# A change to a kernel

A Trainium2 kernel in raw Bass. Each change is traced through the code before it is run; then its result is given, and at the end why.

## The inputs

From the reference program:

~~~python
kernel_name = 'mk_prb_d1_jaxref_r8_4c99b2'
~~~

The reference program's inputs, by name, type and shape:

~~~text
L0_attn_x: float32 [8, 512, 128]
L0_attn_ln_w: float32 [128]
L0_attn_ln_b: float32 [128]
L0_attn_uv_w: float32 [640, 128]
L0_attn_uv_b: float32 [640]
L0_attn_gamma: float32 [2, 128]
L0_attn_beta: float32 [2, 128]
L0_attn_w: float32 [127]
L0_attn_o_w: float32 [128, 256]
L0_attn_o_b: float32 [128]
L0_ffn_W_router: float32 [128, 8]
L0_ffn_W_up: float32 [8, 128, 512]
L0_ffn_W_down: float32 [8, 512, 128]
L0_ffn_W_sh_up: float32 [128, 512]
L0_ffn_W_sh_down: float32 [512, 128]
~~~

## The kernel

This version passes the check below. Parts that the changes do not touch are left out, as marked.

~~~python
from contextlib import ExitStack
import numpy as np
import concourse.bass as bass
from concourse import mybir
from concourse.bass import ds
F32 = mybir.dt.float32
F32R = mybir.dt.float32r
I32 = mybir.dt.int32
ALU = mybir.AluOpType
ACT = mybir.ActivationFunctionType
AX = mybir.AxisListType
P = 128
B, T, D = 8, 512, 128
NT = B * T // P
TB = T // P
EU = 256
S = 128
HALF = S // 2
NE, H, TOPK = 8, 512, 2
HC = H // P
WREL = 127
EPS = 1e-5
START = 1
SLOT_TILES = TOPK * NT + NE
X0, ROW_W = 2, D + 4
SENT_W = D + 2
FIRST = 4
ROUNDS = 1 + NE
SPARE = 1 + TOPK * NT * P
RESULT_ROWS = SPARE + SLOT_TILES * P + NT * P
BIAS_W = T + (TB - 1) * P
UVC = 768
BASE, BSW = 512, 640
C_ID, C_LT, C_REV, C_ORDER, C_ROW = 0, 128, 256, 384, 392
C_COS = C_ROW + SLOT_TILES
C_SIN = C_COS + T
C_W = C_SIN + T
def shape_constants():
# ... lines 39 to 42 left out
    c[:, C_ORDER:C_ORDER + NE] = NE - np.arange(NE)
    c[:, C_ROW:C_ROW + SLOT_TILES] = SPARE + np.arange(P)[:, None] + P * np.arange(SLOT_TILES)[None, :]
    part = np.arange(HALF, dtype=np.float32) / np.float32(HALF)
    inv = np.power(10000.0, part.astype(np.float64)).astype(np.float32)
    angle = (np.arange(T, dtype=np.float32)[None, :] * inv[:, None]).astype(np.float64)
    c[:, C_COS:C_COS + T] = np.concatenate([np.cos(angle), np.cos(angle)])
    c[:, C_SIN:C_SIN + T] = np.concatenate([-np.sin(angle), np.sin(angle)])
    return c
def build(nc, x, ln_w, ln_b, uv_w, uv_b, gamma, beta, w, o_w, o_b,
# ... lines 52 to 54 left out
    slots_in = nc.dram_tensor("slots_in", (SLOT_TILES * P, ROW_W), F32).ap()
    results = nc.dram_tensor("results", (RESULT_ROWS, D), F32).ap()
    by_distance = nc.dram_tensor("by_distance", (1, 2 * T), F32).ap()
    slots_in_v = slots_in.rearrange("(s p) d -> p s d", p=P)
    results_v = results[1:SPARE].rearrange("(k n p) d -> p k n d", k=TOPK, p=P)
    with ExitStack() as ctx:
        def sb(name, shape, dt=F32):
            return ctx.enter_context(nc.sbuf_tensor(name, shape, dt))
        def bank(name):
            return ctx.enter_context(nc.psum_tensor(name, [P, 512], F32))
        def sem(name):
            return ctx.enter_context(nc.semaphore(name))
        uvw_hi, uvw_lo = sb("uvw_hi", [P, UVC], F32R), sb("uvw_lo", [P, UVC], F32R)
        ow = sb("ow", [P, 2 * D])
        shup_hi, shup_lo = sb("shup_hi", [P, H], F32R), sb("shup_lo", [P, H], F32R)
        shdn = sb("shdn", [P, HC, D])
        wup_hi, wup_lo = sb("wup_hi", [P, NE, H], F32R), sb("wup_lo", [P, NE, H], F32R)
        wdn = sb("wdn", [P, NE, HC, D])
        x_all = sb("x_all", [P, NT, D])
        xs2 = sb("xs2", [P, TB, D])
        x2_hi, x2_lo = sb("x2_hi", [P, T], F32R), sb("x2_lo", [P, T], F32R)
        x1_hi, x1_lo = sb("x1_hi", [P, T], F32R), sb("x1_lo", [P, T], F32R)
        v = sb("v", [P, TB, EU])
        qk_hi, qk_lo = sb("qk_hi", [P, 2, T], F32R), sb("qk_lo", [P, 2, T], F32R)
        g = sb("g", [P, 2, T])
        kern = sb("kern", [P, TB, T])
        cos_sin = sb("cos_sin", [P, 2, T])
        base_qk = sb("base_qk", [P, 2, 2, T])
        bias_t = sb("bias_t", [P, BIAS_W])
        cst = sb("cst", [P, C_COS])
        ident, below = cst[:, C_ID:C_ID + P], cst[:, C_LT:C_LT + P]
        ones = sb("ones", [P, P])
        zeros = sb("zeros", [P, ROW_W])
        w_sb = sb("w_sb", [1, WREL])
        N_ROWS = NT * ROW_W
        work = sb("work", [P, N_ROWS + 7680])
        def cut(at, shape):
            n = int(np.prod(shape))
            v = work[:, at:at + n]
            names = "abcd"[:len(shape)]
            return v.rearrange(f"p ({' '.join(names)}) -> p {' '.join(names)}", **dict(zip(names, shape)))
        xs1 = cut(0, (NT, ROW_W))
        silu_b, ut, vf = [cut(N_ROWS + k * 1024, (2, T)) for k in range(3)]
        vf = cut(N_ROWS + 2048, (TB, EU))
        rot1, rot2, sh = [cut(N_ROWS + k * 1024, (2, T)) for k in range(3, 6)]
        out_t = cut(N_ROWS + 6144, (T,))
        stage = cut(N_ROWS + 6656, (2, H))
        early = wdn[:, :, :, :].rearrange("p e c d -> p (e c d)")
        def early_cut(at, shape):
            n = int(np.prod(shape))
            names = "abcd"[:len(shape)]
            return early[:, at:at + n].rearrange(f"p ({' '.join(names)}) -> p {' '.join(names)}", **dict(zip(names, shape)))
        others, first, second, chosen, prod, place = [early_cut(k * NT * NE, (NT, NE)) for k in range(6)]
        best = early_cut(1536, (TOPK, NT))
        after = early_cut(1600, (SLOT_TILES, NE))
        sums = early_cut(2176, (2, 16 + NT, NE))
        route_xt = early_cut(2944, (TB, D)), early_cut(3456, (TB, D))
        dist_row = early[0:1, 0:2 * T]
        st = early_cut(1024, (NT, 6))
        uv_raw, ow_raw = early_cut(2944, (6, P)), early_cut(2944 + 768, (2, P))
        lnb_row, uv_lnb = early_cut(1216, (P,)), early_cut(2176, (4, P))
        spare_g = g[:, :, :].rearrange("p t d -> p (t d)")
        uvt_v, lnb_bc = spare_g[:, 0:EU], spare_g[:, EU:EU + P]
        hid, hid_t = cut(9344, (2, H)), cut(10368, (2, H))
        slot_y = cut(11392, (4, D))
        sx_hi, sx_lo = sb("sx_hi", [P, 2 * P], F32R), sb("sx_lo", [P, 2 * P], F32R)
        half = [w[:, :, :].rearrange("p e h -> p (e h)").bitcast(F32).rearrange("p (b k t d) -> p b k t d", b=B // 2, k=TOPK, t=TB)
                for w in (wup_hi, wup_lo)]
        picked = [half[b * 2 // B][:, b % (B // 2)] for b in range(B)]
        slot_x = sb("slot_x", [P, 2, 2, ROW_W])
        row_sum, spare_row = sb("row_sum", [P, 8, 2]), sb("spare_row", [P, 2])
        dest = sb("dest", [P, 8], I32)
        mean_s, mean_d, var_s = sb("mean_s", [P, NT]), sb("mean_d", [P, NT]), sb("var_s", [P, NT])
        neg_mean, minus_half = sb("neg_mean", [P, NT]), sb("minus_half", [P, 2, NT])
        inv, per_var = sb("inv", [P, 2, NT]), sb("per_var", [P, NT])
        inv1, inv2 = inv[:, 0], inv[:, 1]
        lnw_c, lnb_c, ob_c = sb("lnw_c", [P, 1]), sb("lnb_c", [P, 1]), sb("ob_c", [P, 1])
        uvb_c, uvbias = sb("uvb_c", [P, 4]), sb("uvbias", [P, 4])
        vb_bc = sb("vb_bc", [P, EU])
        gam, gam_sw = sb("gam", [P, 2]), sb("gam_sw", [P, 2])
        bet, bet_sw = sb("bet", [P, 2]), sb("bet_sw", [P, 2])
        wr = sb("wr", [P, NE])
        probs = sb("probs", [P, NT, NE])
        denom = sb("denom", [P, NT])
        weight = sb("weight", [P, TOPK, NT])
        slot_f = sb("slot_f", [P, TOPK, NT])
        slot_i = sb("slot_i", [P, TOPK, NT], I32)
        tiles_i = sb("tiles_i", [P, NE], I32)
        tiles_n = sb("tiles_n", [P, NE], I32)
        ends = sb("ends", [P, 2, 4 + NE])
        starts = sb("starts", [P, NE])
        owner_f = sb("owner_f", [P, SLOT_TILES])
        owner = sb("owner", [P, SLOT_TILES], I32)
        banks = [bank(f"bank{i}") for i in range(8)]
        ld = {n: sem(f"ld_{n}") for n in
              ("ident", "cst", "lnw", "lnb", "lnb_c", "cols", "turn_cols", "wr", "ob", "wide", "cos_sin", "uv", "ow", "x0", "x1", "x2", "x3", "w", "dist", "bias")}
        ld_w = [sem(f"ld_w{i}") for i in range(ROUNDS)]
        ld_wdn = sem("ld_wdn")
        zero_filled, tokens_sent = sem("zero_filled"), sem("tokens_sent")
        zeros_set = sem("zeros_set")
        pads_set, dist_made, bias_turned = sem("pads_set"), sem("dist_made"), sem("bias_turned")
        bias_kept = sem("bias_kept")
        uv_turned, uv_copied, uv_bias_mm = sem("uv_turned"), sem("uv_copied"), sem("uv_bias_mm")
        vb_made, lnb_made, uvb_parts, uvb_made = sem("vb_made"), sem("lnb_made"), sem("uvb_parts"), sem("uvb_made")
        uvw_made, ow_turned, ow_made, silu_loaded = sem("uvw_made"), sem("ow_turned"), sem("ow_made"), sem("silu_loaded")
        w_hi_made, w_lo_made = sem("w_hi_made"), sem("w_lo_made")
        var_made, inv_made = sem("var_made"), sem("inv_made")
        stat_chain, route_chain = sem("stat_chain"), sem("route_chain")
        rx_copied, logits_made, probs_made = (
            sem("rx_copied"), sem("logits_made"), sem("probs_made"))
        chosen_made, counted = sem("chosen_made"), sem("counted")
        slots_made, routed = sem("slots_made"), sem("routed")
        xs2_made, xs1_made = sem("xs2_made"), sem("xs1_made")
        ring_ready = sem("ring_ready")
        x2_hi_made, x2_lo_made, x1_hi_made, x1_lo_made = sem("x2_hi_made"), sem("x2_lo_made"), sem("x1_hi_made"), sem("x1_lo_made")
        silu_b_made, ut_made, v_biased, v_made = sem("silu_b_made"), sem("ut_made"), sem("v_biased"), sem("v_made")
        base_made, rot1_made, rot2_made, qk_made, qk_hi_made, qk_lo_made = (
            sem("base_made"), sem("rot1_made"), sem("rot2_made"), sem("qk_made"), sem("qk_hi_made"), sem("qk_lo_made"))
        kern_biased, kern_made, av_done = sem("kern_biased"), sem("kern_made"), sem("av_done")
        g_made = sem("g_made")
        sh_relu, sh_made, shdn_done = sem("sh_relu"), sem("sh_made"), sem("shdn_done")
        ld_shdn = sem("ld_shdn")
        out_acc, out_t_made, rows_added, mixed = (
            sem("out_acc"), sem("out_t_made"), sem("rows_added"), sem("mixed"))
        ld_slots = [sem("ld_slots0"), sem("ld_slots1")]
        row_summed, dest_parts, dest_made, returning = sem("row_summed"), sem("dest_parts"), sem("dest_made"), sem("returning")
        returned = [sem(f"returned{i}") for i in range(4)]
        sx_turned, sx_hi_made, sx_lo_made, up_done, relu_done, hid_turned, hid_t_made, dn_done, y_made = (
            sem("sx_turned"), sem("sx_hi_made"), sem("sx_lo_made"), sem("up_done"), sem("relu_done"),
            sem("hid_turned"), sem("hid_t_made"), sem("dn_done"), sem("y_made"))
        sending = sem("sending")
        fetched = [sem(f"fetched{i}") for i in range(B)]
        half_sum, sum_made, stored = sem("half_sum"), sem("sum_made"), sem("stored")
        block = ctx.enter_context(nc.Block())
        def part_of(half, r):
            chunks = "p (c d) -> p c d"
            hi = half == "hi"
            if r == 0:
                return (shup_hi if hi else shup_lo)[:, :].rearrange(chunks, c=HC)
            return (wup_hi if hi else wup_lo)[:, r - 1, :].rearrange(chunks, c=HC)
        def staged(r):
            return stage[:, r % 2, :].rearrange("p (c d) -> p c d", c=HC)
        LAST = B - 1
        RING = [("x2", 0), ("base", 0), ("bsw", 0), ("x1", 0), ("rt", 0)]
        for b in range(B):
            up, gates = [("sh0", b), ("sh1", b)], [("u0", b), ("u1", b)]
            RING += [("v0", b), ("v1", b)] + (up + gates if b > 0 else gates + up)
            RING += [("rt", 4)] if b == 1 else []
            RING += [("qk0", b), ("qk1", b)]
            RING += [("rt", 5)] if b == 1 else []
            RING += [("qk2", b), ("qk3", b)]
            RING += [("sh2", b), ("sh3", b)]
            RING += [("rt", 1)] if b == 0 else []
            RING += [("fin", b - 1)] if 0 < b < LAST else []
            if b < B - 1:
                RING += [("x2", b + 1)]
                RING += [("rt", 6)] if b == 1 else []
                RING += [("base", b + 1), ("bsw", b + 1)]
                RING += [("rt", 2)] if b == 0 else [("rt", 7)] if b == 1 else []
                RING += [("x1", b + 1)]
                RING += [("rt", 3)] if b == 0 else []
            if b >= LAST - 1:
                RING += [("fin", b)]
        AT = {slot: n for n, slot in enumerate(RING)}
        def ring(name, b):
            return banks[AT[name, b] % 4]
        def ready(name, b):
            return AT[name, b] + 1
        P_AV, P_OUT, P_ROUTE = banks[4:6], banks[6], banks[7]
        P_SX, P_UP, P_HT, P_Y = (banks[0], banks[7]), banks[1:3], banks[3:5], banks[5:7]
        LAG_UP, LAG_HT, LAG_DN, LAG_BACK = 1, 3, 4, 5
        STEPS = SLOT_TILES + LAG_BACK
        UNROLL = 8
        class Tile:
            def __init__(self, looped, const):
                self.looped, self.const = looped, const
            def back(self, lag):
                return Tile(self.looped, self.const - lag)
            def plus(self, k, by=1):
                k += by * self.const
                return k if isinstance(self.looped, int) else self.looped * by + k
            def is_at_least(self, n):
                return not isinstance(self.looped, int) or self.const >= n
            def exists(self):
                return not isinstance(self.looped, int) or 0 <= self.const < SLOT_TILES
        def sequence_turns(eng, turn):
            for b in range(LAST):
                turn(b, b == 0, False, b)
        def expert_steps(eng, step, load=None):
            def several(turn, first, last=STEPS):
                at = Tile(turn, first)
                ids = load(at) if load else [None] * UNROLL
                for j in range(min(UNROLL, last - first)):
                    step(at.back(-j), j, ids[j])
            several(0, 0)
            with eng.Fori(0, SLOT_TILES // UNROLL - 1) as i:
                several(i * UNROLL, UNROLL)
            several(0, SLOT_TILES)
        def fetch(eng, b, k):
            eng.dma_start(picked[b][:, k], results_v[:, k, b * TB:(b + 1) * TB, :]).then_inc(fetched[b], 16)
        @block.sync
        def _(sp):
            def load_rows(c, a, z):
                sp.dma_start(x_all[:, a:z, :], x_v[:, a:z, :]).then_inc(ld[f"x{c}"], 16)
            sp.dma_start(w_sb[:, :], w.rearrange("(a n) -> a n", a=1)).then_inc(ld["w"], 16)
            load_rows(0, 0, FIRST)
            load_rows(1, FIRST, 12)
            for dst, dst_sw, src in ((gam, gam_sw, gamma), (bet, bet_sw, beta)):
                for to, of in ((dst[:, :], src), (dst_sw[0:HALF, :], src[:, HALF:S]), (dst_sw[HALF:S, :], src[:, 0:HALF])):
                    sp.dma_start(to, of.rearrange("a s -> s a"), allow_slow_non_contiguous=True).then_inc(ld["turn_cols"], 16)
            sp.dma_start(vb_bc[:, :], uv_b[EU:2 * EU].rearrange("(a e) -> a e", a=1).broadcast_to([P, EU])).then_inc(ld["wide"], 16)
            sp.wait_ge(ld["dist"], 16)
            sp.dma_start(bias_t[:, :], bass.AP(by_distance.tensor, by_distance.offset, [[1, P], [1, BIAS_W]])).then_inc(ld["bias"], 16)
            sp.dma_start(cos_sin[:, :, :], consts[:, C_COS:C_W].rearrange("p (a t) -> p a t", a=2)).then_inc(ld["cos_sin"], 16)
            load_rows(2, 12, 20)
            sp.dma_start(wr[:, :], w_router, allow_slow_non_contiguous=True).then_inc(ld["wr"], 16)
            load_rows(3, 20, NT)
            sp.dma_start(ob_c[:, :], o_b.rearrange("(p a) -> p a", a=1), allow_slow_non_contiguous=True).then_inc(ld["ob"], 16)
            sp.dma_start(shdn[:, :, :], w_sh_down.rearrange("(c p) d -> p c d", p=P)).then_inc(ld_shdn, 16)
            def load_up(r):
                if r >= 2:
                    sp.wait_ge(w_lo_made, r - 1)
                sp.dma_start(stage[:, r % 2, :], w_up[r - 1]).then_inc(ld_w[r], 16)
            load_up(1)
            load_up(2)
            sp.wait_ge(zeros_set, 1)
            sp.dma_start(slots_in_v, zeros[:, :].unsqueeze(1).broadcast_to([P, SLOT_TILES, ROW_W])).then_inc(zero_filled, 16)
            for r in range(3, ROUNDS):
                load_up(r)
            sp.wait_ge(routed, 1)
            for e in range(0, NE, 2):
                sp.dma_start(wdn[:, e:e + 2], w_down[e:e + 2].rearrange("e (c p) d -> p e c d", p=P)).then_inc(ld_wdn, 16)
            sp.wait_ge(tokens_sent, 16 * TOPK * NT)
            n_pairs = SLOT_TILES // 4
            def load_group(at, h):
                sp.dma_start(slot_x[:, h], slots_in_v[:, at, :]).then_inc(ld_slots[h], 16)
            for h in range(2):
                load_group(slice(2 * h, 2 * h + 2), h)
            with sp.Fori(0, n_pairs - 1) as i:
                for h in range(2):
                    sp.wait_ge(sx_turned, i * 4 + (2 * h + 2))
                    sp.wait_ge(dest_made, i * 4 + (2 * h + 2))
                    load_group(ds(i * 4 + (2 * h + 4), 2), h)
            for r in range(4):
                sp.wait_ge(returned[r], 16 * n_pairs)
            for b in range(B):
                fetch(sp, b, 0)
                fetch(sp, b, 1)
            for b in range(B):
                sp.wait_ge(sum_made, b + 1)
                if b == LAST:
                    sp.wait_ge(mixed, START + B)
                sp.dma_start(out_v[:, b * TB:(b + 1) * TB, :], x_all[:, b * TB:(b + 1) * TB, :]).then_inc(stored, 16)
            sp.wait_ge(stored, B * 16)
        @block.scalar
        def _(act):
            for s in (base_made, out_t_made, sh_relu, sh_made, silu_b_made, ut_made, v_made):
                act.sem_inc(s, START)
            def cols(dst, src):
                act.dma_start(dst, src, allow_slow_non_contiguous=True).then_inc(ld["cols"], 16)
            act.dma_start(ident, consts[:, C_ID:C_ID + P]).then_inc(ld["ident"], 16)
            act.dma_start(uv_raw[:, 0:5, :], uv_w.rearrange("(c p) h -> p c h", p=P)).then_inc(ld["uv"], 16)
            act.dma_start(uv_raw[0:HALF, 5, :], uv_w[2 * EU + HALF:2 * EU + S]).then_inc(ld["uv"], 16)
            act.dma_start(uv_raw[HALF:S, 5, :], uv_w[2 * EU:2 * EU + HALF]).then_inc(ld["uv"], 16)
            as_col = "(p a) -> p a"
            act.dma_start(lnw_c[:, :], ln_w.rearrange(as_col, a=1), allow_slow_non_contiguous=True).then_inc(ld["lnw"], 16)
            act.dma_start(lnb_row, ln_b.rearrange("(a h) -> a h", a=1).broadcast_to([P, D])).then_inc(ld["lnb"], 16)
            cols(uvb_c[:, 0:2], uv_b[0:EU].rearrange("(a p) -> p a", p=P))
            cols(uvb_c[:, 2:3], uv_b[2 * EU:2 * EU + S].rearrange(as_col, a=1))
            cols(uvb_c[0:HALF, 3:4], uv_b[2 * EU + HALF:2 * EU + S].rearrange(as_col, a=1))
            cols(uvb_c[HALF:S, 3:4], uv_b[2 * EU:2 * EU + HALF].rearrange(as_col, a=1))
            act.wait_ge(dist_made, 1)
            act.dma_start(by_distance, dist_row[:, :]).then_inc(ld["dist"], 16)
            act.dma_start(lnb_c[:, :], ln_b.rearrange(as_col, a=1), allow_slow_non_contiguous=True).then_inc(ld["lnb_c"], 16)
            act.dma_start(ow_raw, o_w.rearrange("p (c e) -> p c e", c=2)).then_inc(ld["ow"], 16)
            act.dma_start(stage[:, 0, :], w_sh_up).then_inc(ld_w[0], 16)
            act.dma_start(cst[:, C_LT:C_COS], consts[:, C_LT:C_COS]).then_inc(ld["cst"], 16)
            act.wait_ge(zeros_set, 1)
            act.activation(silu_b[:, 0, 0:1], zeros[:, 0:1], ACT.Silu).then_inc(silu_loaded, 1)
            def turned_weights():
                act.wait_ge(uv_turned, 1)
                act.wait_ge(ld["lnw"], 16)
                act.activation(uvw_hi[:, 0:512], banks[4][:, :], ACT.Copy, scale=lnw_c[:, :]).then_inc(uv_copied, 1)
                act.activation(uvw_hi[:, 512:UVC], banks[5][:, 0:UVC - 512], ACT.Copy, scale=lnw_c[:, :]).then_inc(uv_copied, 1)
            def value_weights():
                act.wait_ge(uvw_made, 1)
                act.copy(uvt_v, banks[4][:, EU:2 * EU])
                act.wait_ge(ld["lnb_c"], 16)
                act.copy(lnb_bc, lnb_c[:, :].broadcast_to([P, P])).then_inc(lnb_made, 1)
            def output_weights():
                act.wait_ge(ow_turned, 1)
                act.copy(ow[:, :], banks[5][:, 0:2 * D]).then_inc(ow_made, 1)
            def score_bias_kept():
                act.wait_ge(bias_turned, 2)
                for n in range(2):
                    act.copy(bias_t[:, n * (BIAS_W // 2):(n + 1) * (BIAS_W // 2)], banks[4 + n][:, 0:BIAS_W // 2]).then_inc(bias_kept, 1)
            def weights_hi(r):
                act.wait_ge(ld_w[r], 16)
                act.copy(part_of("hi", r), staged(r)).then_inc(w_hi_made, 1)
            def routing_copied(g):
                act.wait_ge(ring_ready, ready("rt", g))
                if g >= 2:
                    act.wait_ge(logits_made, g - 1)
                act.copy(route_xt[g % 2].rearrange("p t d -> p (t d)"), ring("rt", g)[:, :]).then_inc(rx_copied, 1)
            def routing_probs():
                act.wait_ge(logits_made, B)
                act.activation(probs[:, :, :].rearrange("p t e -> p (t e)"), P_ROUTE[:, 0:NT * NE], ACT.Sigmoid)\
                   .then_inc(probs_made, 1)
            def of_ring(name, b):
                act.wait_ge(ring_ready, ready(name, b))
                return ring(name, b)[:, :]
            def second_rows_hi(b):
                act.copy(x2_hi[:, :], of_ring("x2", b)).then_inc(x2_hi_made, 1)
            def first_rows_hi(b):
                act.copy(x1_hi[:, :], of_ring("x1", b)).then_inc(x1_hi_made, 1)
            def base_silu(b):
                act.wait_ge(qk_made, START + b)
                act.wait_ge(base_made, START + b * 4)
                for n, name in enumerate(("base", "bsw")):
                    act.activation(silu_b[:, n, :], of_ring(name, b), ACT.Silu, bias=uvbias[:, 2 + n:3 + n])\
                       .then_inc(silu_b_made, 1)
                for n, (by, plus) in enumerate(((gam, bet), (gam_sw, bet_sw))):
                    act.wait_ge(silu_b_made, START + b * 2 + (n + 1))
                    for k in range(2):
                        act.activation(base_qk[:, n, k, :], silu_b[:, n, :], ACT.Identity, bias=plus[:, k:k + 1], scale=by[:, k:k + 1])\
                           .then_inc(base_made, 1)
            def v_silu(b):
                for n in range(2):
                    act.wait_ge(v_biased, START + b * 2 + (n + 1))
                    act.wait_ge(av_done, START + b * TB)
                    part = vf[:, 2 * n:2 * n + 2, :].rearrange("p t e -> p (t e)")
                    act.activation(v[:, 2 * n:2 * n + 2, :].rearrange("p t e -> p (t e)"), part, ACT.Silu).then_inc(v_made, 1)
            def u_silu(b):
                act.wait_ge(g_made, START + b * 2)
                for n in range(2):
                    act.activation(ut[:, n, :], of_ring(f"u{n}", b), ACT.Silu, bias=uvbias[:, n:n + 1])\
                       .then_inc(ut_made, 1)
            def shared_relu(b, c):
                product = of_ring(f"sh{c}", b)
                act.wait_ge(shdn_done, START + b * HC + (c - 1) if c >= 2 else START + b * HC)
                act.activation(sh[:, c % 2, :], product, ACT.Relu).then_inc(sh_relu, 1)
            def shared_square(b, c):
                act.wait_ge(sh_relu, START + b * HC + (c + 1))
                act.activation(sh[:, c % 2, :], sh[:, c % 2, :], ACT.Square).then_inc(sh_made, 1)
            def output_out(b):
                act.wait_ge(out_acc, START + b + 1)
                if b >= 1:
                    act.wait_ge(ring_ready, ready("fin", b - 1))
                act.activation(out_t, P_OUT[:, :], ACT.Identity, bias=ob_c[:, :]).then_inc(out_t_made, 1)
# ... lines 404 to 466 left out
            def step(s, j, _):
                if s.exists():
                    act.wait_ge(sx_turned, s.plus(1))
                    if s.is_at_least(2):
                        act.wait_ge(up_done, s.plus(-1))
                    act.copy(sx_hi[:, j % 2 * P:j % 2 * P + P], P_SX[j % 2][:, 0:P]).then_inc(sx_hi_made, 1)
                n, h = s.back(LAG_HT), (j - LAG_HT) % 2
                if n.exists():
                    act.wait_ge(hid_turned, n.plus(1))
                    if n.is_at_least(2):
                        act.wait_ge(dn_done, n.plus(-1))
                    act.activation(hid_t[:, h, :], P_HT[h][:, :], ACT.Square).then_inc(hid_t_made, 1)
                n, h = s.back(LAG_UP), (j - LAG_UP) % 2
                if n.exists():
                    act.wait_ge(up_done, n.plus(1))
                    if n.is_at_least(2):
                        act.wait_ge(hid_turned, n.plus(-1))
                    act.activation(hid[:, h, :], P_UP[h][:, :], ACT.Relu).then_inc(relu_done, 1)
# ... lines 485 to 488 left out
        def _(dve):
# ... lines 490 to 492 left out
            def link(chain, ins):
                count[chain.name] = count.get(chain.name, 0) + 1
                ins.then_inc(chain, 1)
                dve.wait_ge(chain, count[chain.name])
# ... lines 497 to 500 left out
            def statistics(c, a, z):
                dve.wait_ge(ld[f"x{c}"], 16)
                for k in range(a, z):
                    count[stat_chain.name] = count.get(stat_chain.name, 0) + 1
                    dve.bn_stats(st[:, k, :], x_all[:, k, :]).then_inc(stat_chain, 1)
            def variances(tiles):
# ... lines 507 to 510 left out
                link(stat_chain, dve.tensor_tensor(var, st[:, tiles, 2], st[:, tiles, 5], ALU.add))
                dve.tensor_scalar(neg_mean[:, tiles], mean, -0.5, None, ALU.mult)
                dve.tensor_scalar(var, var, 1.0 / D, None, ALU.mult)
                link(stat_chain, dve.tensor_tensor(apart, apart, apart, ALU.mult))
                link(stat_chain, dve.scalar_tensor_tensor(var, apart, 0.25, var, ALU.mult, ALU.add))
                link(stat_chain, dve.tensor_scalar(inv1[:, tiles], var, EPS, None, ALU.add))
                link(stat_chain, dve.reciprocal(per_var[:, tiles], inv1[:, tiles]))
                link(stat_chain, dve.tensor_tensor(inv2[:, tiles], var, per_var[:, tiles], ALU.mult))
                dve.tensor_scalar(inv2[:, tiles], inv2[:, tiles], EPS, None, ALU.add).then_inc(var_made, 1)
            statistics(0, 0, FIRST)
            variances(slice(0, FIRST))
            def first_norm(b):
                dve.wait_ge(inv_made, (1, 2, 3, 3, 3, 5, 5, 5)[b])
                for t in range(b * TB, b * TB + TB):
                    last = dve.tensor_scalar(xs1[:, t, X0:X0 + D], x_all[:, t, :], neg_mean[:, t:t + 1], inv1[:, t:t + 1],
                                             ALU.add, ALU.mult)
                last.then_inc(xs1_made, 1)
            def second_norm(b, first=False):
                if not first:
                    dve.wait_ge(ring_ready, ready("x2", b - 1))
                dve.wait_ge(xs1_made, b + 1)
                dve.wait_ge(inv_made, (1, 2, 4, 4, 4, 6, 6, 6)[b])
                for t in range(TB):
                    n = b * TB + t
                    last = dve.tensor_scalar(xs2[:, t, :], xs1[:, n, X0:X0 + D], inv2[:, n:n + 1], None, ALU.mult)
                last.then_inc(xs2_made, 1)
            def second_rows_lo(b):
                dve.wait_ge(x2_hi_made, b + 1)
                dve.tensor_tensor(x2_lo[:, :], ring("x2", b)[:, :], x2_hi[:, :].bitcast(F32), ALU.subtract).then_inc(x2_lo_made, 1)
            def first_rows_lo(b):
                dve.wait_ge(x1_hi_made, b + 1)
                dve.tensor_tensor(x1_lo[:, :], ring("x1", b)[:, :], x1_hi[:, :].bitcast(F32), ALU.subtract).then_inc(x1_lo_made, 1)
# ... lines 543 to 545 left out
            def select(k, which, p):
                link(route_chain, dve.tensor_reduce(weight[:, k, :], p, AX.X, ALU.max))
                link(route_chain, dve.tensor_tensor(prod, p, weight[:, k, :].unsqueeze(2).broadcast_to(every), ALU.is_equal))
                link(route_chain, dve.tensor_tensor(prod, prod, order, ALU.mult))
                link(route_chain, dve.tensor_reduce(best[:, k, :], prod, AX.X, ALU.max))
                link(route_chain, dve.tensor_tensor(which, prod, best[:, k, :].unsqueeze(2).broadcast_to(every), ALU.is_equal))
            def routing_first():
                dve.wait_ge(probs_made, 1)
                dve.wait_ge(ld["dist"], 16)
                select(0, first, probs[:, :, :])
            def routing_second():
                link(route_chain, dve.scalar_tensor_tensor(others.rearrange(flat), first.rearrange(flat), -2.0,
                                                           probs[:, :, :].rearrange(flat), ALU.mult, ALU.add))
                select(1, second, others)
                dve.tensor_tensor(chosen.rearrange(flat), first.rearrange(flat), second.rearrange(flat), ALU.add)\
                   .then_inc(chosen_made, 1)
            def routing_weights():
                dve.memset(sums, 0.0)
                link(route_chain, dve.tensor_tensor(denom[:, :], weight[:, 0, :], weight[:, 1, :], ALU.add))
                link(route_chain, dve.tensor_scalar(denom[:, :], denom[:, :], 1e-6, None, ALU.add))
                link(route_chain, dve.reciprocal(denom[:, :], denom[:, :]))
                for k, at in enumerate((0, SENT_W)):
                    dve.tensor_scalar(xs1[:, :, at], cst[:, C_ROW:C_ROW + NT], float(1 - SPARE + k * NT * P), None, ALU.add)
                    dve.tensor_tensor(xs1[:, :, at + 1], weight[:, k, :], denom[:, :], ALU.mult)
            def routing_counts():
                dve.wait_ge(counted, 1)
                dve.tensor_copy(place.rearrange(flat), P_ROUTE[:, 0:NT * NE])
                link(route_chain, dve.tensor_copy(sums[:, 0, 16:, :].rearrange(flat), P_ROUTE[:, NT * NE:2 * NT * NE]))
                for n in range(5):
                    src, dst, by = sums[:, n % 2], sums[:, (n + 1) % 2], 1 << n
                    link(route_chain, dve.tensor_tensor(dst[:, 16:16 + NT, :], src[:, 16:16 + NT, :],
                                                        src[:, 16 - by:16 - by + NT, :], ALU.add))
            run = sums[:, 1]
            def routing_tiles():
                link(route_chain, dve.tensor_scalar(tiles_i[:, :], run[:, 15 + NT, :], float(P - 1), None, ALU.add))
                link(route_chain, dve.tensor_scalar(tiles_n[:, :], tiles_i[:, :], 7, None, ALU.logical_shift_right))
                link(route_chain, dve.tensor_copy(ends[:, 0, 4:], tiles_n[:, :]))
                for n in range(3):
                    src, dst, by = ends[:, n % 2], ends[:, (n + 1) % 2], 1 << n
                    link(route_chain, dve.tensor_tensor(dst[:, 4:], src[:, 4:], src[:, 4 - by:4 - by + NE], ALU.add))
                link(route_chain, dve.tensor_scalar(starts[:, :], ends[:, 1, 3:3 + NE], float(P), None, ALU.mult))
            def routing_slots():
                link(route_chain, dve.tensor_tensor(place, run[:, 15:15 + NT, :], place, ALU.add))
# ... lines 589 to 595 left out
            def routing_owners():
                link(route_chain, dve.tensor_scalar(ends[:, 0, 4:], ends[:, 1, 4:], float(P), float(SPARE), ALU.mult, ALU.add))
                link(route_chain, dve.tensor_tensor(
                    after, cst[:, C_ROW:C_ROW + SLOT_TILES].unsqueeze(2).broadcast_to([P, SLOT_TILES, NE]),
                    ends[:, 0, 4:].unsqueeze(1).broadcast_to([P, SLOT_TILES, NE]), ALU.is_ge))
                link(route_chain, dve.tensor_reduce(owner_f[:, :], after, AX.X, ALU.add))
                dve.tensor_scalar(owner[:, :], owner_f[:, :], float(NE - 1), None, ALU.min).then_inc(routed, 1)
            def rotate_base(b):
                dve.wait_ge(base_made, START + b * 4 + 2)
                dve.wait_ge(qk_lo_made, START + b)
                dve.tensor_tensor(rot1, base_qk[:, 0], cos_sin[:, 0:1, :].broadcast_to([P, 2, T]), ALU.mult)\
                   .then_inc(rot1_made, 1)
                dve.wait_ge(base_made, START + b * 4 + 4)
                dve.tensor_tensor(rot2, base_qk[:, 1], cos_sin[:, 1:2, :].broadcast_to([P, 2, T]), ALU.mult)\
                   .then_inc(rot2_made, 1)
            def rotate_sum(b):
                dve.wait_ge(rot1_made, b + 1)
                dve.wait_ge(rot2_made, START + b + 1)
                dve.tensor_tensor(rot1, rot1, rot2, ALU.add).then_inc(qk_made, 1)
            def qk_split(b):
                dve.wait_ge(qk_hi_made, b + 1)
                dve.wait_ge(qk_made, START + b + 1)
                dve.tensor_tensor(qk_lo[:, :, :], rot1, qk_hi[:, :, :].bitcast(F32), ALU.subtract).then_inc(qk_lo_made, 1)
            def v_bias(b):
                dve.wait_ge(v_made, START + b * 2)
                for n in range(2):
                    dve.wait_ge(ring_ready, ready(f"v{n}", b))
                    dve.tensor_tensor(vf[:, 2 * n:2 * n + 2, :], ring(f"v{n}", b)[:, :].rearrange("p (t e) -> p t e", t=2),
                                      vb_bc[:, :].unsqueeze(1).broadcast_to([P, 2, EU]), ALU.add).then_inc(v_biased, 1)
            def kernel_square(b, j):
                dve.wait_ge(ring_ready, ready(f"qk{j}", b))
                if j == 0:
                    dve.wait_ge(av_done, START + b * TB)
                at = (TB - 1 - j) * P
                dve.scalar_tensor_tensor(kern[:, j, :], ring(f"qk{j}", b)[:, :], float(S) ** -0.5,
                                         bias_t[:, at:at + T], ALU.mult, ALU.add).then_inc(kern_biased, 1)
                dve.wait_ge(kern_biased, START + b * TB + (j + 1))
                dve.scalar_tensor_tensor(kern[:, j, :], kern[:, j, :], 0.0, kern[:, j, :],
                                         ALU.max, ALU.mult).then_inc(kern_made, 1)
            def gate(b):
                dve.wait_ge(out_acc, START + b)
                for n in range(2):
                    dve.wait_ge(av_done, START + b * TB + TB)
                    dve.wait_ge(ut_made, START + b * 2 + (n + 1))
                    dve.tensor_tensor(g[:, n, :], P_AV[n][:, :], ut[:, n, :], ALU.mult).then_inc(g_made, 1)
            def mix(b):
                rows = x_all[:, b * TB:(b + 1) * TB, :]
                if b == LAST:
                    dve.wait_ge(sum_made, B)
                dve.tensor_tensor(rows, rows, xs1[:, b * TB:(b + 1) * TB, X0:X0 + D], ALU.add).then_inc(rows_added, 1)
                dve.wait_ge(ring_ready, ready("fin", b))
                dve.wait_ge(rows_added, b + 1)
                dve.tensor_tensor(rows, ring("fin", b)[:, :].rearrange("p (t d) -> p t d", t=TB), rows, ALU.add).then_inc(mixed, 1)
            def weights_lo(r):
                dve.wait_ge(w_hi_made, r + 1)
                dve.tensor_tensor(part_of("lo", r), staged(r), part_of("hi", r).bitcast(F32), ALU.subtract).then_inc(w_lo_made, 1)
            def combine(b):
                rows = x_all[:, b * TB:(b + 1) * TB, :]
                dve.wait_ge(fetched[b], TOPK * 16)
                dve.tensor_tensor(rows, rows, picked[b][:, 0], ALU.add).then_inc(half_sum, 1)
                dve.wait_ge(half_sum, b + 1)
                dve.tensor_tensor(rows, rows, picked[b][:, 1], ALU.add).then_inc(sum_made, 1)
# ... lines 658 to 722 left out
            dve.wait_ge(ld["cols"], 4 * 16)
            dve.wait_ge(uvb_parts, 3)
            dve.tensor_tensor(uvbias[:, :], uvbias[:, :], uvb_c[:, :], ALU.add).then_inc(uvb_made, 1)
            dve.wait_ge(uv_copied, 2)
            dve.scalar_tensor_tensor(uvw_lo[:, 512:UVC], banks[5][:, 0:UVC - 512], lnw_c[:, :], uvw_hi[:, 512:UVC].bitcast(F32),
                                     ALU.mult, ALU.subtract)
            dve.scalar_tensor_tensor(uvw_lo[:, 0:512], banks[4][:, :], lnw_c[:, :], uvw_hi[:, 0:512].bitcast(F32),
                                     ALU.mult, ALU.subtract).then_inc(uvw_made, 1)
            second_rows_lo(0)
            statistics(1, FIRST, 12)
            statistics(2, 12, 20)
            dve.wait_ge(uv_bias_mm, 1)
            dve.wait_ge(ld["wide"], 16)
            dve.tensor_tensor(vb_bc[:, :], banks[6][:, 0:EU], vb_bc[:, :], ALU.add).then_inc(vb_made, 1)
            dve.wait_ge(vb_made, 1)
            v_bias(0)
            dve.wait_ge(ld["cos_sin"], 16)
            rotate_base(0)
            rotate_sum(0)
            first_rows_lo(0)
            weights_lo(0)
            dve.wait_ge(ld["cst"], 16)
            sequence_turns(dve, turn)
            gate(LAST - 1)
            mix(LAST - 1)
            dve.wait_ge(w_lo_made, ROUNDS)
            def step(s, j, _):
                if s.exists():
                    dve.wait_ge(sx_hi_made, s.plus(1))
                    at = j % 2 * P
                    dve.tensor_tensor(sx_lo[:, at:at + P], P_SX[j % 2][:, 0:P], sx_hi[:, at:at + P].bitcast(F32),
                                      ALU.subtract).then_inc(sx_lo_made, 1)
                n, k = s.back(LAG_DN), (j - LAG_DN) % 4
                if n.exists():
                    dve.wait_ge(dn_done, n.plus(1))
                    if n.is_at_least(4):
                        dve.wait_ge(returned[k], n.back(k).plus(0, by=4))
                    w_at = (j - LAG_DN) % UNROLL
                    times = row_sum[:, w_at, 1:2]
                    dve.tensor_scalar(slot_y[:, k, :], P_Y[k % 2][:, 0:D], times, None, ALU.mult).then_inc(y_made, 1)
                if s.exists() and j % 2 == 1:
                    g, pair = j // 2 % 2, slice(j - 1, j + 1)
                    row_of = row_sum[:, pair, 0]
                    if s.is_at_least(3):
                        dve.wait_ge(dest_made, s.plus(-1))
                    dve.tensor_tensor(row_sum[:, pair, :], slot_x[:, g, :, 0:2], slot_x[:, g, :, SENT_W:ROW_W], ALU.add)\
                       .then_inc(row_summed, 2)
                    dve.wait_ge(row_summed, s.plus(1))
                    dve.scalar_tensor_tensor(spare_row[:, :], row_of, 0.0, cst[:, C_ROW:C_ROW + SLOT_TILES][:, ds(s.plus(-1), 2)],
                                             ALU.is_equal, ALU.mult).then_inc(dest_parts, 2)
                    dve.wait_ge(dest_parts, s.plus(1))
                    dve.tensor_tensor(dest[:, pair], row_of, spare_row[:, :], ALU.add).then_inc(dest_made, 2)
            expert_steps(dve, step)
            turn(LAST, False, True, LAST)
            for b in (0, 1, 2):
                combine(b)
            gate(LAST)
            for b in (3, 4, 5, 6, LAST):
                combine(b)
            mix(LAST)
        @block.gpsimd
        def _(pool):
            def root(part, tiles):
                pool.tensor_tensor(inv[:, part, tiles], inv[:, part, tiles], minus_half[:, part, tiles], ALU.pow).then_inc(inv_made, 1)
            def turned(n):
                end = w_sb[0:1, n - 1:n]
                return bass.AP(end.tensor, end.offset, [list(end.ap[0]), [-1, n]])
            pool.wait_ge(ld["w"], 16)
            top = T - (WREL + 1) // 2 + 1
            pool.tensor_copy(dist_row[:, 0:top], w_sb[:, WREL - 1:WREL].broadcast_to([1, top]))
            pool.tensor_copy(dist_row[:, top:top + WREL - 1], turned(WREL - 1))
            pool.tensor_copy(dist_row[:, top + WREL - 1:top + 2 * WREL - 1], turned(WREL))
            low = top + 2 * WREL - 1
            pool.tensor_copy(dist_row[:, low:2 * T], w_sb[:, 0:1].broadcast_to([1, 2 * T - low])).then_inc(dist_made, 1)
            pool.wait_ge(pads_set, 1)
            pool.wait_ge(var_made, 1)
            root(slice(0, 2), slice(0, FIRST))
            pool.wait_ge(var_made, 2)
            root(slice(0, 2), slice(FIRST, 8))
            root(0, slice(8, 20))
            root(1, slice(8, 20))
            pool.wait_ge(var_made, 3)
            root(0, slice(20, NT))
            root(1, slice(20, NT))
            pool.wait_ge(zero_filled, 16)
            pool.wait_ge(slots_made, 1)
            pool.sem_inc(sending, 1)
            for t in range(NT):
                for k in range(TOPK):
                    at = slice(k * 2, k * 2 + SENT_W)
                    pool.indirect_dma_start(slots_in, bass.IndirectOffsetOnAxis(slot_i[:, k, t:t + 1], 0),
                                            xs1[:, t, at], None, element_offset=k * 2).then_inc(tokens_sent, 16)
            def step(s, j, _):
                n, k, at = s.back(LAG_BACK), (j - LAG_BACK) % 4, (j - LAG_BACK) % UNROLL
                if n.exists():
                    pool.wait_ge(y_made, n.plus(1))
                    pool.sem_inc(returning, 1)
                    pool.indirect_dma_start(results, bass.IndirectOffsetOnAxis(dest[:, at:at + 1], 0),
                                            slot_y[:, k, :], None).then_inc(returned[k], 16)
            expert_steps(pool, step)
        @block.tensor
        def _(pe):
            for s in (shdn_done, av_done, out_acc):
                pe.sem_inc(s, START)
            def product(dst, w_hi, w_lo, m_hi, m_lo, start=True, stop=True):
                pe.matmul(dst, w_hi, m_lo, start=start, stop=False)
                pe.matmul(dst, w_lo, m_hi, start=False, stop=False)
                return pe.matmul(dst, w_hi, m_hi, start=False, stop=stop)
            pe.wait_ge(ld["ident"], 16)
            pe.wait_ge(ld["uv"], 3 * 16)
            for c in range(4):
                pe.transpose(banks[4][:, c * P:(c + 1) * P], uv_raw[:, c, :], ident)
            for c in range(2):
                last = pe.transpose(banks[5][:, c * P:(c + 1) * P], uv_raw[:, 4 + c, :], ident)
            last.then_inc(uv_turned, 1)
            def output_weights():
                pe.wait_ge(ld["ow"], 16)
                pe.wait_ge(uvw_made, 1)
                for c in range(2):
                    last = pe.transpose(banks[5][:, c * P:(c + 1) * P], ow_raw[:, c, :], ident)
                last.then_inc(ow_turned, 1)
            def value_bias():
                pe.wait_ge(lnb_made, 1)
                pe.matmul(banks[6][:, 0:EU], lnb_bc, uvt_v, start=True, stop=True).then_inc(uv_bias_mm, 1)
            def score_bias():
                pe.wait_ge(ld["cst"], 16)
                pe.wait_ge(ld["bias"], 16)
                pe.wait_ge(ow_made, 1)
                for n in range(2):
                    pe.matmul(banks[4 + n][:, 0:BIAS_W // 2], cst[:, C_REV:C_REV + P],
                              bias_t[:, n * (BIAS_W // 2):(n + 1) * (BIAS_W // 2)], start=True, stop=True).then_inc(bias_turned, 1)
            def routing_logits(g):
                pe.wait_ge(rx_copied, g + 1)
                for t in range(TB):
                    n = (g * TB + t) * NE
                    last = pe.matmul(P_ROUTE[:, n:n + NE], route_xt[g % 2][:, t, :], wr[:, :], start=True, stop=True)
                last.then_inc(logits_made, 1)
            def routing_counted():
                pe.wait_ge(chosen_made, 1)
                picks = chosen.rearrange("p t e -> p (t e)")
                pe.matmul(P_ROUTE[:, 0:NT * NE], below, picks, start=True, stop=True)
                pe.matmul(P_ROUTE[:, NT * NE:2 * NT * NE], ones[:, :], picks, start=True, stop=True).then_inc(counted, 1)
            READ = {"x2": (x2_lo_made, 1, 1), "x1": (x1_lo_made, 1, 1), "base": (silu_b_made, 2, 1), "bsw": (silu_b_made, 2, 2),
                    "v0": (v_biased, 2, 1), "v1": (v_biased, 2, 2), "u0": (ut_made, 2, 1), "u1": (ut_made, 2, 2), "fin": (mixed, 1, 1)}
            for c in range(4):
                READ[f"sh{c}"], READ[f"qk{c}"] = (sh_relu, 4, c + 1), (kern_biased, 4, c + 1)
            def ring_free(name, b):
                if AT[name, b] >= 4:
                    by, of = RING[AT[name, b] - 4]
                    if by == "rt":
                        pe.wait_ge(rx_copied, of + 1)
                    else:
                        read, per, nth = READ[by]
                        pe.wait_ge(read, START + of * per + nth)
            def turned(name, b, made, row):
                pe.wait_ge(made, b + 1)
                ring_free(name, b)
                for t in range(TB):
                    last = pe.transpose(ring(name, b)[:, t * P:(t + 1) * P], row(t), ident)
                last.then_inc(ring_ready, 1)
            def uv_part(name, b, at):
                ring_free(name, b)
                product(ring(name, b)[:, :], uvw_hi[:, at:at + P], uvw_lo[:, at:at + P], x2_hi[:, :], x2_lo[:, :])\
                    .then_inc(ring_ready, 1)
            def v_part(b, n):
                ring_free(f"v{n}", b)
                for t in range(2):
                    rows = slice((2 * n + t) * P, (2 * n + t + 1) * P)
                    last = product(ring(f"v{n}", b)[:, t * EU:(t + 1) * EU], x2_hi[:, rows], x2_lo[:, rows],
                                   uvw_hi[:, EU:2 * EU], uvw_lo[:, EU:2 * EU])
                last.then_inc(ring_ready, 1)
            def shared_up(b, c):
                ring_free(f"sh{c}", b)
                product(ring(f"sh{c}", b)[:, :], shup_hi[:, c * P:(c + 1) * P], shup_lo[:, c * P:(c + 1) * P],
                        x1_hi[:, :], x1_lo[:, :]).then_inc(ring_ready, 1)
            def shared_down(b, c):
                pe.wait_ge(sh_made, START + b * HC + (c + 1))
                pe.matmul(P_OUT[:, :], shdn[:, c, :], sh[:, c % 2, :], start=(c == 0), stop=False).then_inc(shdn_done, 1)
            def scores(b, j):
                ring_free(f"qk{j}", b)
                keys = slice(j * P, (j + 1) * P)
                product(ring(f"qk{j}", b)[:, :], qk_hi[:, 1, keys], qk_lo[:, 1, keys], qk_hi[:, 0, :], qk_lo[:, 0, :])\
                    .then_inc(ring_ready, 1)
            def values(b, j):
                pe.wait_ge(kern_made, b * TB + (j + 1))
                if j == 0:
                    pe.wait_ge(v_made, START + b * 2 + 2)
                    pe.wait_ge(g_made, START + b * 2)
                for e in range(2):
                    last = pe.matmul(P_AV[e][:, :], v[:, j, e * P:(e + 1) * P], kern[:, j, :], start=(j == 0), stop=(j == TB - 1))
                last.then_inc(av_done, 1)
            def output(b):
                for e in range(2):
                    pe.wait_ge(g_made, START + b * 2 + (e + 1))
                    last = pe.matmul(P_OUT[:, :], ow[:, e * D:(e + 1) * D], g[:, e, :], start=False, stop=(e == 1))
                last.then_inc(out_acc, 1)
            def output_turned(b):
                pe.wait_ge(out_t_made, START + b + 1)
                ring_free("fin", b)
                for t in range(TB):
                    last = pe.transpose(ring("fin", b)[:, t * P:(t + 1) * P], out_t[:, t * P:(t + 1) * P], ident)
                last.then_inc(ring_ready, 1)
            def routing_turned(g):
                turned("rt", g, xs1_made, lambda t: xs1[:, g * TB + t, X0:X0 + D])
            def second_rows_turned(b):
                turned("x2", b, xs2_made, lambda t: xs2[:, t, :])
            def first_rows_turned(b):
                turned("x1", b, xs1_made, lambda t: xs1[:, b * TB + t, X0:X0 + D])
            def base_part(b):
                pe.wait_ge(x2_lo_made, START + b + 1)
                uv_part("base", b, BASE)
                uv_part("bsw", b, BSW)
# ... lines 935 to 1019 left out
            def load(s):
                ahead = LAG_DN if s.is_at_least(LAG_DN) else 0
                n = ahead + UNROLL if s.exists() else ahead
                pe.load(id_regs[:n], owner[0:1, ds(s.back(ahead).plus(0), n)])
                ids = [pe.snap(r, min_val=0, max_val=NE - 1) for r in id_regs[:n]]
                def one(k):
                    return ids[ahead + k] if 0 <= ahead + k < n else None
                return [(one(j - LAG_UP), one(j - LAG_DN)) for j in range(UNROLL)]
            def step(s, j, experts):
                up_e, dn_e = experts
                if s.exists():
                    g = j // 2 % 2
                    pe.wait_ge(ld_slots[g], s.back(j % 4).plus(16, by=4))
                    if s.is_at_least(2):
                        pe.wait_ge(sx_lo_made, s.plus(-1))
                    pe.transpose(P_SX[j % 2][:, 0:P], slot_x[:, g, j % 2, X0:X0 + D], ident).then_inc(sx_turned, 1)
                n, h = s.back(LAG_HT), (j - LAG_HT) % 2
                if n.exists():
                    pe.wait_ge(relu_done, n.plus(1))
                    if n.is_at_least(2):
                        pe.wait_ge(hid_t_made, n.plus(-1))
                    for c in range(HC):
                        last = pe.transpose(P_HT[h][:, c * P:(c + 1) * P], hid[:, h, c * P:(c + 1) * P], ident)
                    last.then_inc(hid_turned, 1)
                n, h = s.back(LAG_UP), (j - LAG_UP) % 2
                if n.exists():
                    pe.wait_ge(sx_lo_made, n.plus(1))
                    if n.is_at_least(2):
                        pe.wait_ge(relu_done, n.plus(-1))
                    rows = slice(h * P, (h + 1) * P)
                    of = ds(up_e, 1)
                    product(P_UP[h][:, :], sx_hi[:, rows], sx_lo[:, rows], wup_hi[:, of, :].rearrange("p a h -> p (a h)"),
                            wup_lo[:, of, :].rearrange("p a h -> p (a h)")).then_inc(up_done, 1)
                n, h = s.back(LAG_DN), (j - LAG_DN) % 2
                if n.exists():
                    pe.wait_ge(hid_t_made, n.plus(1))
                    if n.is_at_least(2):
                        pe.wait_ge(y_made, n.plus(-1))
                    of = ds(dn_e, 1)
                    for c in range(HC):
                        rows = slice(c * P, (c + 1) * P)
                        last = pe.matmul(P_Y[h][:, 0:D], hid_t[:, h, rows], wdn[:, of, c, :].rearrange("p a d -> p (a d)"),
                                         start=(c == 0), stop=(c == HC - 1))
                    last.then_inc(dn_done, 1)
# ... lines 1064 to 1068 left out
_INS = ["L0_attn_x", "L0_attn_ln_w", "L0_attn_ln_b", "L0_attn_uv_w", "L0_attn_uv_b", "L0_attn_gamma", "L0_attn_beta",
        "L0_attn_w", "L0_attn_o_w", "L0_attn_o_b", "L0_ffn_W_router", "L0_ffn_W_up", "L0_ffn_W_down",
        "L0_ffn_W_sh_up", "L0_ffn_W_sh_down"]
def kernel(**inputs):
# ... lines 1073 to 1078 left out
    for name in _INS:
        a = _np.ascontiguousarray(inputs[name])
        arrays[f"in_{name}"] = a
        args.append(nc.dram_tensor(f"in_{name}", a.shape, _mybir.dt.from_np(a.dtype), kind="ExternalInput").ap())
    arrays["shape_constants"] = shape_constants()
    args.append(nc.dram_tensor("shape_constants", (P, C_W), F32, kind="ExternalInput").ap())
    args.append(nc.dram_tensor("out_0", (B, T, D), F32, kind="ExternalOutput").ap())
# ... lines 1086 to 1089 left out
~~~

## The check

Each version is built for the chip and then run in the instruction-level simulator with its race detector on. The run must end, and the outputs must be finite and agree with the reference within bounds. A version can fail by a data race, a semaphore race, a deadlock, NaN or inf, wrong values, a read of memory that it has not written, or a refusal by the build. The simulator fills memory that was never written with NaN and refuses most reads of bytes that still belong to an earlier tile.

## Change 1, to the kernel above

~~~diff
--- before.py
+++ after.py
@@ -150,7 +150,8 @@
               ("ident", "cst", "lnw", "lnb", "lnb_c", "cols", "turn_cols", "wr", "ob", "wide", "cos_sin", "uv", "ow", "x0", "x1", "x2", "x3", "w", "dist", "bias")}
         ld_w = [sem(f"ld_w{i}") for i in range(ROUNDS)]
         ld_wdn = sem("ld_wdn")
-        zero_filled, tokens_sent = sem("zero_filled"), sem("tokens_sent")
+        zero_filled = sem("zero_filled")
+        tokens_sent = [sem(f"tokens_sent{k}") for k in range(TOPK)]
         zeros_set = sem("zeros_set")
         pads_set, dist_made, bias_turned = sem("pads_set"), sem("dist_made"), sem("bias_turned")
         bias_kept = sem("bias_kept")
@@ -284,7 +285,8 @@
             sp.wait_ge(routed, 1)
             for e in range(0, NE, 2):
                 sp.dma_start(wdn[:, e:e + 2], w_down[e:e + 2].rearrange("e (c p) d -> p e c d", p=P)).then_inc(ld_wdn, 16)
-            sp.wait_ge(tokens_sent, 16 * TOPK * NT)
+            for k in range(TOPK):
+                sp.wait_ge(tokens_sent[k], 16 * NT)
             n_pairs = SLOT_TILES // 4
             def load_group(at, h):
                 sp.dma_start(slot_x[:, h], slots_in_v[:, at, :]).then_inc(ld_slots[h], 16)
@@ -810,8 +812,10 @@
             for t in range(NT):
                 for k in range(TOPK):
                     at = slice(k * 2, k * 2 + SENT_W)
+                    if t > 0:
+                        pool.wait_ge(tokens_sent[k], 16 * t)
                     pool.indirect_dma_start(slots_in, bass.IndirectOffsetOnAxis(slot_i[:, k, t:t + 1], 0),
-                                            xs1[:, t, at], None, element_offset=k * 2).then_inc(tokens_sent, 16)
+                                            xs1[:, t, at], None, element_offset=k * 2).then_inc(tokens_sent[k], 16)
             def step(s, j, _):
                 n, k, at = s.back(LAG_BACK), (j - LAG_BACK) % 4, (j - LAG_BACK) % UNROLL
                 if n.exists():
~~~

### Trace

1. Hunks, in order.
 - Hunk 1: the semaphore `tokens_sent` becomes a list of two, `tokens_sent0` and `tokens_sent1`. `zero_filled` keeps its name.
 - Hunk 2 (SP): one wait for `16 * TOPK * NT` = 1024 becomes two waits for `16 * NT` = 512.
 - Hunk 3 (Pool): before each scatter with t > 0 there is a wait for `16 * t` on `tokens_sent[k]`, and the increment goes to `tokens_sent[k]`.
 - No buffer, bank, shape or index changes.

2. Names. The printed uses of `tokens_sent` are the definition, the SP wait and the Pool increment, and all three are rewritten with an index. Parts of the scalar, vector and tensor blocks are left out (`turn`, `routing_slots` and others); the diff touches none of them, so nothing is claimed about them. `sem(...)` enters each new semaphore in the ExitStack as before. The printed list (20 in `ld`, 9 in `ld_w`, and the named ones) comes to somewhat over a hundred, and the Trainium skill's overview gives 256 per NeuronCore. One more fits.

3. Pool loop, first trip. NT = 8*512/128 = 32.
 - t=0, k=0: no wait, a scatter issues and adds 16 to semaphore 0.
 - t=0, k=1: no wait, a scatter issues and adds 16 to semaphore 1.
 - t=1, k=0: waits for semaphore 0 >= 16. The only increment issued to it so far is the t=0 scatter, which is ahead on the same queue.
 - t=1, k=1: waits for semaphore 1 >= 16, supplied by the t=0, k=1 scatter.

4. Middle and last trips. At t=16 the wait is for 256, and exactly 16 scatters of that k have issued, giving 256. At t=31 it is for 496, and 31 scatters give 496. After the last one each semaphore ends at 512. Could a wait ask for one increment more than was issued? No: `16 * t` counts trips 0..t-1, all earlier in Pool program order. The DMAs run on their own engines and do not need Pool to pass its wait before completing, so there is no cycle here.

5. Can different increments meet a wait? The DMA page of the Trainium skill says that with two DMAs in flight on one semaphore, a partial threshold can pass on the later one's early completions. Here semaphore k never has two in flight, since trip t issues only after all t earlier ones of that k have completed. When `wait_ge(tokens_sent[k], 16 * t)` is evaluated the issued total is exactly 16t, so only full completion satisfies it. The k=0 and k=1 scatters overlap, but on separate semaphores.

6. SP side. `sp.wait_ge(tokens_sent[k], 16 * NT)` runs for k=0 and k=1. 512 is the full sum of 32 scatters on each, so both passing means all 64 scatters landed before `load_group` reads `slots_in`. Is one of them omitted? `range(TOPK)` is 0, 1, matching Pool's inner loop. The loop variable k in the SP function is not read later: `fetch(sp, b, 0)` passes constants.

7. Overlap of memory. Scatter (t,k) reads `xs1[:, t, k*2:k*2+130]` and writes row `slot_i[:, k, t]` at element offset 2k, 130 wide in a 132-wide row. The source range for k=1 is 2..131, inside `ROW_W`. k=0 and k=1 at one t both read xs1, which is harmless. Destination rows are one slot per (token, choice); `routing_slots`, which computes them, is partly left out, but the change neither moves it nor loosens any order. Every pair of scatters ordered before by nothing is now either the same or more strictly ordered. The zero fill is still ahead through `pool.wait_ge(zero_filled, 16)`.

8. Slower Pool: can another engine be trapped? Pool's `sem_inc(sending, 1)` stays before the loop, so any consumer would see it no later. The later Pool work, `expert_steps(pool, step)`, starts after trip 31 has issued; it waits for `y_made`, which depends on SP's slot loads, which depend on the two semaphores that complete on their own. Vector waits on `returned[k]` only after `n.is_at_least(4)`, fed by those Pool steps. The chain stays acyclic. Nothing printed writes over the live part of xs1: `hid` at 9344, `hid_t` and `slot_y` all lie above N_ROWS = 4224, so a later read by a scatter still finds its rows.

9. Legality. `wait_ge` on Pool with an integer is already used for `slots_made`, and each DMA increment is 16. No new operand appears.

10. Weighing. No fault was found. The riskiest new access is the SP read of `slots_in` by `load_group`, now behind two counts; it is closed by the loop `sp.wait_ge(tokens_sent[k], 16 * NT)` over both values of k. The change should only add order and cost time, so a pass is forecast.

Verdict before the run: it passes the check (chance of passing: 96 in 100).

### Result

The version passed the check. It also gave the right result on a Trainium2 chip.

## Why change 1 passed

A near version failed with a semaphore race:

~~~text
SemaphoreRace: Pool (I-1790) waits for semaphore $131 tokens_sent >= 16, which can be met by Pool (I-1784) (incremented it to 16) and also by Pool (I-1787) (incremented it to 32): on hardware the wait may pass after either.
~~~

From that version to this one:

~~~diff
--- before.py
+++ after.py
@@ -151,5 +151,6 @@
         ld_w = [sem(f"ld_w{i}") for i in range(ROUNDS)]
         ld_wdn = sem("ld_wdn")
-        zero_filled, tokens_sent = sem("zero_filled"), sem("tokens_sent")
+        zero_filled = sem("zero_filled")
+        tokens_sent = [sem(f"tokens_sent{k}") for k in range(TOPK)]
         zeros_set = sem("zeros_set")
         pads_set, dist_made, bias_turned = sem("pads_set"), sem("dist_made"), sem("bias_turned")
@@ -285,5 +286,6 @@
             for e in range(0, NE, 2):
                 sp.dma_start(wdn[:, e:e + 2], w_down[e:e + 2].rearrange("e (c p) d -> p e c d", p=P)).then_inc(ld_wdn, 16)
-            sp.wait_ge(tokens_sent, 16 * TOPK * NT)
+            for k in range(TOPK):
+                sp.wait_ge(tokens_sent[k], 16 * NT)
             n_pairs = SLOT_TILES // 4
             def load_group(at, h):
@@ -812,7 +814,7 @@
                     at = slice(k * 2, k * 2 + SENT_W)
                     if t > 0:
-                        pool.wait_ge(tokens_sent, 16 * (t * TOPK + k - 1))
+                        pool.wait_ge(tokens_sent[k], 16 * t)
                     pool.indirect_dma_start(slots_in, bass.IndirectOffsetOnAxis(slot_i[:, k, t:t + 1], 0),
-                                            xs1[:, t, at], None, element_offset=k * 2).then_inc(tokens_sent, 16)
+                                            xs1[:, t, at], None, element_offset=k * 2).then_inc(tokens_sent[k], 16)
             def step(s, j, _):
                 n, k, at = s.back(LAG_BACK), (j - LAG_BACK) % 4, (j - LAG_BACK) % UNROLL
~~~

The easiest place to break was the new throttle in Pool's scatter loop: one count shared by both scatters cannot say which of them landed. The near version did that. At t=1, k=0 its `pool.wait_ge(tokens_sent, 16 * (t * TOPK + k - 1))` asks for 16 after two scatters (t=0, k=0 and k=1) have issued, for a possible total of 32. The message says the wait by I-1790 "can be met by" I-1784 (to 16) "and also by" I-1787 (to 32); that these are the two t=0 scatters is likely, by this arithmetic.

This version has `tokens_sent[k]` and `pool.wait_ge(tokens_sent[k], 16 * t)`. Before trip t exactly t scatters have incremented semaphore k, total 16t: 16 at t=1, 496 at t=31. The wait needs all of them, so each semaphore has one DMA in flight at most. SP then waits for `16 * NT` = 512 on each, all 64 scatters, before `load_group` reads `slots_in`.

The rule is in the Trainium skill's DMA page: completion is not in issue order, and two DMAs in flight on one semaphore can satisfy a wait early. The message applies it. The original kernel was protected because its only wait was for the full 1024.

The trace in hindsight. The forecast was right. Step 5 decided it: the issued total equals 16t when the wait is evaluated, so only full completion passes. Steps 3, 4 and 6 recount correctly (32 trips, 256 at t=16, 496, 512).

Step 8 argues too little for "Nothing printed writes over the live part of xs1": it checks only the neighbouring cuts of `work`, while `first_norm` writes `xs1[:, t, X0:X0 + D]` and `routing_weights` writes columns 0, 1, 130 and 131. Their place before the scatters, through `slots_made`, rests on left-out lines. Step 7's "one slot per (token, choice)" also rests on left-out lines of `routing_slots`. The result settles both doubts for this input, and that the wait chain ends.

To carry over. When waits are added inside a loop of DMAs that share a semaphore, compare each wait value with the total issued on that semaphore so far; if the wait asks for less, and the increments it does not count are not ordered after those it counts, it does not identify which DMA landed, and separate semaphores per stream, each waited to its full total, do.
